# Expert routing tables rebuilt with fewer vector steps, transposed rows held in the `xn_sb` buffer, scatters delayed

A Trainium2 kernel in raw Bass, reviewed for correctness before it was run.

## The reference

~~~python
import numpy as np
import jax
import jax.numpy as jnp
def _softmax(x, axis=-1):
    return jax.nn.softmax(x, axis=axis)
def _gelu(x):
    return jax.nn.gelu(x, approximate=True)
def _silu(x):
    return jax.nn.silu(x)
def _sigmoid(x):
    return jax.nn.sigmoid(x)
def _layernorm(x, axis=-1, eps=1e-05):
    m = jnp.mean(x, axis=axis, keepdims=True)
    v = jnp.var(x, axis=axis, keepdims=True)
    return (x - m) / jnp.sqrt(v + eps)
def _scatter_add(tgt, idx, src, axis=0):
    return tgt.at[idx].add(src)
def _segment_sum(src, seg, n):
    return jax.ops.segment_sum(src, seg, n)
kernel_name = 'mk_recurrent_d1_jaxref_r8_e8dd9a'
def setup_inputs(seed: int=0):
    np.random.seed(seed)
    _w = jnp.asarray
    def _L0_attn_setup():
        import jax, jax.numpy as jnp
        import numpy as np
        N_EMBD = 128
        N_ATTN = 128
        N_HEAD = 16
        N_LAYER = 12
        LAYER_ID = 5
        CTX = 256
        BATCH = 8
        HEAD_SIZE = N_ATTN // N_HEAD
        K_CLAMP = 60.0
        K_EPS = 1e-16
        def _time_decay_init():
            first = 1
            f1 = 3.0 + (LAYER_ID - first) / (N_LAYER - 1 - first) * (1.2 - 3.0)
            f2 = 0.65 + (LAYER_ID - first) / (N_LAYER - 1 - first) * (0.4 - 0.65)
            if LAYER_ID == first:
                f1 += 0.5
            if LAYER_ID == N_LAYER - 2:
                f2 = 0.4
            if LAYER_ID == N_LAYER - 1:
                f2 = 0.37
            h = np.arange(N_HEAD, dtype=np.float64)
            decay_speed = np.power(f2, h / (N_HEAD - 1) * 7) * f1
            return np.log(decay_speed).astype(np.float32)[:, None]
        key = jax.random.key(seed)
        ks = jax.random.split(key, 5)
        x = jax.random.normal(ks[0], (BATCH, CTX, N_EMBD), dtype=jnp.float32)
        tm = np.ones((1, 1, N_EMBD), dtype=np.float32)
        tm[0, 0, :N_EMBD // 2] = 0.0
        scale = 0.02
        return {'x': x, 'time_decay': jnp.asarray(_time_decay_init()), 'time_first': jnp.full((N_HEAD, 1), np.log(0.3), dtype=jnp.float32), 'time_mix': jnp.asarray(tm), 'Wk': jax.random.normal(ks[1], (N_ATTN, N_EMBD), dtype=jnp.float32) * scale, 'Wv': jax.random.normal(ks[2], (N_ATTN, N_EMBD), dtype=jnp.float32) * scale, 'Wr': jax.random.normal(ks[3], (N_ATTN, N_EMBD), dtype=jnp.float32) * scale, 'Wo': jax.random.normal(ks[4], (N_EMBD, N_ATTN), dtype=jnp.float32) * scale}
    _L0_attn_in = _L0_attn_setup()
    def _L0_ffn_setup():
        import jax, jax.numpy as jnp
        import numpy as np
        B, T, D, H, E = (4, 256, 128, 512, 8)
        key = jax.random.key(seed)
        ks = jax.random.split(key, 7)
        x = jax.random.normal(ks[0], (B, T, D), dtype=jnp.float32)
        Wg = jax.random.normal(ks[1], (D, E), dtype=jnp.float32) / np.sqrt(D)
        bg = jax.random.normal(ks[2], (E,), dtype=jnp.float32) * 0.01
        W1 = jax.random.normal(ks[3], (E, D, H), dtype=jnp.float32) / np.sqrt(D)
        b1 = jax.random.normal(ks[4], (E, H), dtype=jnp.float32) * 0.01
        W2 = jax.random.normal(ks[5], (E, H, D), dtype=jnp.float32) / np.sqrt(H)
        b2 = jax.random.normal(ks[6], (E, D), dtype=jnp.float32) * 0.01
        return {'x': x, 'Wg': Wg, 'bg': bg, 'W1': W1, 'b1': b1, 'W2': W2, 'b2': b2}
    _L0_ffn_in = _L0_ffn_setup()
    _d = {'L0_attn_x': _L0_attn_in['x'], 'L0_attn_time_decay': _L0_attn_in['time_decay'], 'L0_attn_time_first': _L0_attn_in['time_first'], 'L0_attn_time_mix': _L0_attn_in['time_mix'], 'L0_attn_Wk': _L0_attn_in['Wk'], 'L0_attn_Wv': _L0_attn_in['Wv'], 'L0_attn_Wr': _L0_attn_in['Wr'], 'L0_attn_Wo': _L0_attn_in['Wo'], 'L0_ffn_Wg': _L0_ffn_in['Wg'], 'L0_ffn_bg': _L0_ffn_in['bg'], 'L0_ffn_W1': _L0_ffn_in['W1'], 'L0_ffn_b1': _L0_ffn_in['b1'], 'L0_ffn_W2': _L0_ffn_in['W2'], 'L0_ffn_b2': _L0_ffn_in['b2']}
    _x0 = _d['L0_attn_x']
    _d['L0_attn_x'] = jax.random.normal(jax.random.fold_in(jax.random.key(seed), 1), (2, 2048, 128), dtype=_x0.dtype)
    del _x0
    return _d
def reference(L0_attn_x, L0_attn_time_decay, L0_attn_time_first, L0_attn_time_mix, L0_attn_Wk, L0_attn_Wv, L0_attn_Wr, L0_attn_Wo, L0_ffn_Wg, L0_ffn_bg, L0_ffn_W1, L0_ffn_b1, L0_ffn_W2, L0_ffn_b2):
    def _L0_attn_ref(x, time_decay, time_first, time_mix, Wk, Wv, Wr, Wo):
        import jax, jax.numpy as jnp
        import numpy as np
        N_EMBD = 128
        N_ATTN = 128
        N_HEAD = 16
        N_LAYER = 12
        LAYER_ID = 5
        CTX = 256
        BATCH = 8
        HEAD_SIZE = N_ATTN // N_HEAD
        K_CLAMP = 60.0
        K_EPS = 1e-16
        def _time_decay_init():
            first = 1
            f1 = 3.0 + (LAYER_ID - first) / (N_LAYER - 1 - first) * (1.2 - 3.0)
            f2 = 0.65 + (LAYER_ID - first) / (N_LAYER - 1 - first) * (0.4 - 0.65)
            if LAYER_ID == first:
                f1 += 0.5
            if LAYER_ID == N_LAYER - 2:
                f2 = 0.4
            if LAYER_ID == N_LAYER - 1:
                f2 = 0.37
            h = np.arange(N_HEAD, dtype=np.float64)
            decay_speed = np.power(f2, h / (N_HEAD - 1) * 7) * f1
            return np.log(decay_speed).astype(np.float32)[:, None]
        B, T, C = x.shape
        H = time_decay.shape[0]
        D = Wk.shape[0] // H
        xs = jnp.pad(x, ((0, 0), (1, 0), (0, 0)))[:, :T]
        xm = x * time_mix + xs * (1.0 - time_mix)
        k = jnp.exp(jnp.minimum(xm @ Wk.T, K_CLAMP))
        v = xm @ Wv.T
        r = xm @ Wr.T
        kv = k * v
        lag = jnp.arange(T)[:, None] - jnp.arange(T)[None, :]
        dec = jnp.exp(time_decay[:, 0])[:, None, None]
        e = jnp.exp(-dec * jnp.maximum(lag - 1, 0).astype(jnp.float32))
        Wm = jnp.where(lag >= 1, e, 0.0)
        Wm = jnp.where(lag == 0, jnp.exp(time_first[:, 0])[:, None, None], Wm)
        kh = k.reshape(B, T, H, D)
        kvh = kv.reshape(B, T, H, D)
        wkv = jnp.einsum('htu,buhd->bthd', Wm, kvh).reshape(B, T, H * D)
        sum_k = jnp.einsum('htu,buhd->bthd', Wm, kh).reshape(B, T, H * D) + K_EPS
        rwkv = jax.nn.sigmoid(r) * wkv / sum_k
        return rwkv @ Wo.T
    def _L0_ffn_ref(x, Wg, bg, W1, b1, W2, b2):
        import jax, jax.numpy as jnp
        import numpy as np
        B, T, D, H, E = (4, 256, 128, 512, 8)
        gate_scores = x @ Wg + bg
        top1 = jnp.argmax(gate_scores, axis=-1)
        onehot = jax.nn.one_hot(top1, Wg.shape[-1], dtype=x.dtype)
        h = jax.nn.relu(jnp.einsum('btd,edh->beth', x, W1) + b1[None, :, None, :])
        y = jnp.einsum('beth,ehd->betd', h, W2) + b2[None, :, None, :]
        out = jnp.einsum('betd,bte->btd', y, onehot)
        return out
    x = L0_attn_x
    xn = _layernorm(x, axis=-1)
    s = _L0_attn_ref(xn, L0_attn_time_decay, L0_attn_time_first, L0_attn_time_mix, L0_attn_Wk, L0_attn_Wv, L0_attn_Wr, L0_attn_Wo)
    g = _silu(_L0_ffn_ref(xn, L0_ffn_Wg, L0_ffn_bg, L0_ffn_W1, L0_ffn_b1, L0_ffn_W2, L0_ffn_b2))
    x = x + s * g
    return x
_drawn_inputs = setup_inputs
def setup_inputs(seed=0):
    import zlib
    import numpy as np
    out = dict(_drawn_inputs(seed))
    spreads = {'L0_attn_time_first': (-1.2039728164672852, 0.6)}
    factors = {'L0_attn_time_decay': 8.0,
     'L0_attn_time_mix': 8.0,
     'L0_attn_Wk': 8.0,
     'L0_attn_Wv': 8.0,
     'L0_attn_Wr': 8.0,
     'L0_attn_Wo': 8.0,
     'L0_ffn_Wg': 8.0,
     'L0_ffn_bg': 8.0,
     'L0_ffn_W1': 8.0,
     'L0_ffn_b1': 44.604,
     'L0_ffn_W2': 8.0,
     'L0_ffn_b2': 200.0}
    for name, (base, spread) in spreads.items():
        noise = np.random.default_rng([zlib.crc32(name.encode()), seed]).standard_normal(out[name].shape)
        drawn = base * np.exp(spread * noise) if base else spread * noise
        out[name] = jnp.asarray(drawn.astype(out[name].dtype))
    for name, factor in factors.items():
        out[name] = (out[name] * factor).astype(out[name].dtype)
    return out
~~~

## The kernel before

This version passed the check below.

Parts that the change does not touch are left out, as marked.

~~~python
from contextlib import ExitStack
import concourse.bass as bass
from concourse import mybir
F32 = mybir.dt.float32
BF16 = mybir.dt.bfloat16
F16 = mybir.dt.float16
I32 = mybir.dt.int32
ALU = mybir.AluOpType
ACT = mybir.ActivationFunctionType
AX = mybir.AxisListType
P = 128
BATCH, T = 2, 2048
TOK = BATCH * T
NT = TOK // P
BLK = 512
TPB = BLK // P
NB = TOK // BLK
NBB = NB // BATCH
HEADS = 16
HEAD = P // HEADS
E = 8
HID = 512
HC = HID // P
RING = 8
OUT_RING = 8
HELD = 16
LAG = 2
DEEP = LAG + 1
W1_RING = 4
BATCHES = [(0, 1), (1, 2)] + [(n, n + 2) for n in range(2, NT, 2)]
BATCH_AT = {first: m for m, (first, end) in enumerate(BATCHES)}
BATCH_OF = [m for m, (first, end) in enumerate(BATCHES) for _ in range(first, end)]
SLOTS = NT + E - 1
TURNS = -(-SLOTS // RING)
NS = TURNS * RING
GROUP = 8
SPARE = NS * P
XLOADS = 8
STAT = 6
LN_EPS = 1e-5
K_EPS = 1e-16
K_CLAMP = 60.0
INV_AFTER = 2 * NBB
EARLY = 3 * NBB
LATE = BATCH * 3 * NBB - EARLY
EXP_AFTER = 9
WARM_UP = 46
TAYLOR = 9
SMALL_DECAY = 0.5
ROUND = 12582912.0
HALF_STEP = 127.0 / 256.0
BQ = E * HC
BK = 3 * BQ
class Steps:
    def __init__(self, eng, sem):
        self.eng, self.sem, self.n = eng, sem, 0
    def link(self, ins, meanwhile=None):
        ins.then_inc(self.sem, 1)
        self.n = self.n + 1
# ... lines 60 to 79 left out
def mixture_kernel(nc, x, time_decay, time_first, time_mix, Wk, Wv, Wr, Wo, Wg, bg, W1, b1, W2, b2, out):
    ctx = ExitStack()
    with ctx:
        def sb(name, shape, dt=F32):
            return ctx.enter_context(nc.sbuf_tensor(name, shape, dt))
        def bank(name):
            return ctx.enter_context(nc.psum_tensor(name, [P, BLK], F32))
        def sem(name):
            return ctx.enter_context(nc.semaphore(name))
        xn_rows = nc.dram_tensor("xn_rows", [TOK, P], F32).ap()
        g_rows = nc.dram_tensor("g_rows", [TOK + SPARE, P], F32).ap()
# ... lines 91 to 142 left out
        nbias = sb("nbias", [P, NT])
        lmax = sb("lmax", [P, NT])
        first = sb("first", [P, E])
        wsel = sb("wsel", [P, BATCH, NT // 2, E])
        wmax = sb("wmax", [P, NT])
        oh = sb("oh", [P, BATCH, E, NT // 2], BF16)
        cum = sb("cum", [P, BATCH, E, NT // 2], BF16)
        rsel = sb("rsel", [P, BATCH, E, NT // 2])
        rank = sb("rank", [P, NT])
        hi_up = sb("hi_up", [P, NT])
        lo_h = sb("lo_h", [P, NT, 2], F16)
        all_on = sb("all_on", [P, E * NT // 2])
        whole_up = sb("whole_up", [P, E])
        place_e = sb("place_e", [P, E])
        ends = sb("ends", [P, E])
        turn_at = sb("turn_at", [P, E])
        row_at = sb("row_at", [P, NT])
        rexp = sb("rexp", [P, NS + E - 1])
        tok1 = sb("tok1", [P, NS + E - 1])
        ranks_e = sb("ranks_e", [P, E])
        moved = sb("moved", [P, NS])
        late = sb("late", [P, NS])
        ttab = sb("ttab", [P, NS], I32)
        hi_h = sb("hi_h", [P, NT, 2], F16)
        iota_s = sb("iota_s", [P, NS])
        padrow = sb("padrow", [P, NS])
        iota_f = sb("iota_f", [P, P])
        iota_q = sb("iota_q", [P, P], F16)
        iota_sh = sb("iota_sh", [P, NT], F16)
        tokc = sb("tokc", [P, NT])
        tokc_h = sb("tokc_h", [P, NT, 2], F16)
        ohlo = sb("ohlo", [P, NT, P], F16)
        ohhi_hidif = sb("ohhi_hidif", [P, 2, NT, NT], F16)
        ohhi, is_hi = ohhi_hidif[:, 0, :, :], ohhi_hidif[:, 1, :, :]
        pad_f = sb("pad_f", [P, NS])
        gidx = sb("gidx", [P, NT], I32)
        sidx = sb("sidx", [P, NS], I32)
        lgT_f = lgT[:, :, :].rearrange("p b t -> p (b t)")
        ecmp, match, rcmp = (lgT_f[:, m * NS * E:m * NS * E + n * E].rearrange("p (n e) -> p n e", e=E)
                             for m, n in enumerate((NS, NS, NT)))
        esum = sb("esum", [P, NS])
        etab = sb("etab", [P, NS], I32)
        xg = [sb(f"xg{j}", [P, P]) for j in range(RING)]
        xgT = sb("xgT", [P, HELD, P])
        wgpad_f = wgpad[:, :, :].rearrange("p j c -> p (j c)")
        w1e = [sb(f"w1e{j}", [P, HID])[:, :] for j in range(2)] + [lgT_f[:, HID:2 * HID], wgpad_f[:, 0:HID]]
        gout = [sb(f"gout{j}", [P, P]) for j in range(OUT_RING)]
        z = sb("z", [P, 2, BLK + 1])
        zk, zkv = z[:, 0, :], z[:, 1, :]
        ohhi_f = ohhi_hidif[:, :, :, :].rearrange("p a n s -> p (a n s)").bitcast(F32)
        hidT = [ohhi_f[:, 0:HID], ohhi_f[:, HID:2 * HID], lgT_f[:, 0:HID]]
        xnT_f = xnT[:, :, :].rearrange("p b t -> p (b t)")
        rw = [xnT_f[:, m * BLK:(m + 1) * BLK] for m in range(NB)]
        ohlo_f = ohlo[:, :, :].rearrange("p n s -> p (n s)").bitcast(F32)
        den, rden, num, signum = (ohlo_f[:, m * BLK:(m + 1) * BLK] for m in range(4))
        psX, psH0, psH1, psT0, psT1, psY, psS, psG = [bank(f"ps{i}") for i in range(8)]
        psT = [psT0, psT1]
        psH = [psH0, psH1, psT0]
        psK = [psY, psH0, psH1]
        psL = [psH0, psH1]
        psB = [psG, psS]
        psR, psW = psX, psY
        ld_x = [sem(f"ld_x{j}") for j in range(XLOADS)]
        ld_proj = sem("ld_proj")
# ... lines 207 to 235 left out
        wg_ready = sem("wg_ready")
        ld_bg = sem("ld_bg")
        logits_ps = sem("logits_ps")
        lg_ready = sem("lg_ready")
        eps_ready = sem("eps_ready")
        gates = sem("gates")
        oh_ready = sem("oh_ready")
        rank_ps = sem("rank_ps")
        onehots = sem("onehots")
        inv_ps = sem("inv_ps")
        gidx_ready = sem("gidx_ready")
        idx_ready = sem("idx_ready")
        experts_ready = sem("experts_ready")
        kvr_ps = sem("kvr_ps")
        kvr_out = sem("kvr_out")
        gathered = [sem(f"gathered{j}") for j in range(RING)]
        scattered = [sem(f"scattered{j}") for j in range(OUT_RING)]
        xgT_ps = sem("xgT_ps")
        layer1_in = sem("layer1_in")
        w1e_in = [sem(f"w1e_in{m}") for m in range(W1_RING)]
        b1T_ps = sem("b1T_ps")
        b1T_ready = sem("b1T_ready")
        hid_ps = sem("hid_ps")
        hid_ready = sem("hid_ready")
        y_ps = sem("y_ps")
        g_ready = sem("g_ready")
# ... lines 262 to 271 left out
        NCONST = 17
        KVR = [(w, c) for b in range(BATCH) for w in range(3) for c in range(b * NBB, (b + 1) * NBB)]
        AFTER_KVR = {pair: m + 1 for m, pair in enumerate(KVR)}
        bank_of = lambda m: psK[m % 3] if m < EARLY else psS
        Y_BANK = [(psG, psY, psT1)[n % 3] for n in range(SLOTS)]
        Y_LAST = [max([m for m in range(n) if Y_BANK[m] is Y_BANK[n]], default=-1) for n in range(SLOTS)]
        S_BANK = [psS, psX] + [psH[n % DEEP] for n in range(SLOTS - DEEP, SLOTS)] + Y_BANK[SLOTS - DEEP:]
# ... lines 279 to 282 left out
        HALF = HN = NT // 2
        block = ctx.enter_context(nc.Block())
        @block.sync
        def _(sp):
            for j in range(XLOADS):
                tiles = slice(j * NT // XLOADS, (j + 1) * NT // XLOADS)
                sp.dma_start(x_sb[:, tiles, :], x_v[:, tiles, :]).then_inc(ld_x[j], 16)
            for t, w in enumerate((Wk, Wv, Wr, Wo)):
                sp.dma_start(wnat[:, t, :], w).then_inc(ld_proj, 16)
            sp.wait_ge(bias_clear, 1)
            for j in range(TPB):
                sp.dma_start(bgp[j * 32:j * 32 + E, :], bg.rearrange("(e o) -> e o", o=1)).then_inc(ld_bg, 16)
            sp.dma_start(b1_nat[:, :], b1.rearrange("e (c h) -> (e c) h", h=P)).then_inc(ld_bias, 16)
            for j in range(3):
                sp.dma_start(b2_nat[j * BQ:j * BQ + E, :], b2).then_inc(ld_bias, 16)
            sp.wait_ge(ld_small, 16 * 2)
            sp.wait_ge(ld_proj, 16 * 4)
            sp.wait_ge(ld_bias, 16 * 4)
            sp.dma_start(w1[:, :, :], W1.rearrange("e d h -> d e h")).then_inc(ld_w1, 16)
            sp.dma_start(w2[:, :, :], W2.rearrange("e (c p) d -> p (e c) d", p=P)).then_inc(ld_w2, 16)
            for b in range(BATCH):
                sp.wait_ge(xn_pool, NBB * (b + 1))
                sp.wait_ge(xn_dve, NBB * (b + 1))
                sp.wait_ge(xn_act, NBB * (b + 1))
                sp.dma_start(xn_v[:, b * HALF:(b + 1) * HALF, :],
                             xn_sb[:, b * HALF:(b + 1) * HALF, :]).then_inc(xn_stored, 16)
            sp.wait_ge(experts_ready, 1)
            sp.wait_ge(idx_ready, 1)
            sp.wait_ge(ld_w1, 16)
            experts = Picks(sp, "sp_expert", etab, E - 1)
            for n in range(SLOTS):
                experts.fetch_for(n)
                if n >= W1_RING:
                    sp.wait_ge(hid_ps, n - W1_RING + 1)
                sp.dma_start(w1e[n % W1_RING], w1[:, bass.ds(experts.of(n), 1), :].rearrange("p o h -> p (o h)")
                             ).then_inc(w1e_in[n % W1_RING], 16)
            for j in range(OUT_RING):
                sp.wait_ge(scattered[j], 16 * len(range(j, SLOTS, OUT_RING)))
            sp.wait_ge(rw_ready, NB)
            for c in range(NB):
                tiles = slice(c * TPB, (c + 1) * TPB)
                sp.dma_start(g_sb[:, tiles, :], g_v[:, tiles, :]).then_inc(g_loaded[c], 16)
            for c in range(NB):
                sp.wait_ge(out_dve, c + 1)
                sp.dma_start(out_v[:, c * TPB:(c + 1) * TPB, :],
                             g_sb[:, c * TPB:(c + 1) * TPB, :]).then_inc(stored, 16)
            sp.wait_ge(stored, 16 * NB)
        @block.gpsimd
        def _(pool):
# ... lines 332 to 335 left out
            step.link(g.memset(ident[:, :], 0.0))
            g.affine_select(out=ident[:, :], in_=ident[:, :], compare_op=ALU.not_equal, fill=1.0, base=0,
                            pattern=[[-1, P]], channel_multiplier=1).then_inc(consts, 1)
            g.memset(bgp[:, :], 0.0)
            g.memset(b2_nat[:, :], 0.0).then_inc(bias_clear, 1)
            step.link(g.memset(wgpad[:, :, :], 0.0))
            step.link(g.memset(before_q[:, :], 0.0))
            g.affine_select(out=before_q[:, :], in_=before_q[:, :], compare_op=ALU.is_gt, fill=-1.0 / P, base=0,
                            pattern=[[1, P]], channel_multiplier=-1).then_inc(consts, 1)
            g.memset(ones_q[:, :], 1.0 / P).then_inc(consts, 1)
            step.link(g.memset(keep[:, :], 1.0))
            g.memset(keep[:, :].rearrange("p (b k) -> p b k", b=BATCH)[:, :, 0], 0.0).then_inc(consts, 1)
            g.memset(all_on[:, :], 1.0).then_inc(consts, 1)
            g.memset(xnT[:, :, 0], 0.0).then_inc(consts, 1)
            for n in range(1, TAYLOR + 1):
                last = g.memset(minus_over_n[:, n - 1:n], -1.0 / n)
            last.then_inc(consts, 1)
            g.iota(first[:, :], pattern=[[-1, E]], base=E, channel_multiplier=0,
                   allow_small_or_imprecise_dtypes=True).then_inc(consts, 1)
            step.link(g.iota(iota_f[:, :], pattern=[[1, P]], base=0, channel_multiplier=0,
                             allow_small_or_imprecise_dtypes=True))
            g.tensor_scalar(iota_q[:, :], iota_f[:, :], -1.0 / P, None, ALU.mult).then_inc(consts, 1)
            step.link(g.iota(iota_s[:, :], pattern=[[1, NS]], base=0, channel_multiplier=0,
                             allow_small_or_imprecise_dtypes=True))
            g.tensor_copy(iota_sh[:, :], iota_s[:, 0:NT]).then_inc(consts, 1)
            g.iota(place_e[:, :], pattern=[[1, E]], base=1, channel_multiplier=0,
                   allow_small_or_imprecise_dtypes=True).then_inc(consts, 1)
            g.iota(ranks_e[:, :], pattern=[[-1, E]], base=E - 1, channel_multiplier=0,
                   allow_small_or_imprecise_dtypes=True).then_inc(consts, 1)
            step.link(g.iota(row_at[:, :], pattern=[[P, NT]], base=0, channel_multiplier=1,
                             allow_small_or_imprecise_dtypes=True))
            g.tensor_scalar(row_at[:, :], row_at[:, :], 1.0 / P, None, ALU.mult).then_inc(consts, 1)
            g.memset(rexp[:, :], -1.0).then_inc(consts, 1)
            g.memset(tok1[:, :], 0.0).then_inc(consts, 1)
            step.link(g.iota(tokc[:, :], pattern=[[P, NT]], base=-TOK // 2, channel_multiplier=1,
                             allow_small_or_imprecise_dtypes=True))
            g.tensor_copy(tokc_h[:, :, :], tokc[:, :].unsqueeze(2).to_broadcast([P, NT, 2])).then_inc(consts, 1)
            g.iota(padrow[:, :], pattern=[[P, NS]], base=TOK + 1, channel_multiplier=1,
                   allow_small_or_imprecise_dtypes=True).then_inc(consts, 1)
            g.memset(z[:, :, :], 0.0).then_inc(consts, 1)
            pool.wait_ge(ld_small, 16 * 2)
            g.tensor_copy(wgpad[:, :, 0:E], wg[:, :].unsqueeze(1).to_broadcast([P, TPB, E])).then_inc(wg_ready, 1)
            pool.wait_ge(dec_ready, 1)
            step.link(g.tensor_scalar(ydec[:, :], dec[:, :], SMALL_DECAY, None, ALU.min))
            g.tensor_scalar(small[:, :], dec[:, :], SMALL_DECAY, None, ALU.is_le)
            step.link(g.tensor_scalar(ytab[:, :], minus_over_n[:, :], ydec[:, 0:1], None, ALU.mult))
            g.tensor_scalar(large[:, :], small[:, :], -1.0, 1.0, ALU.mult, ALU.add)
            step.link(g.tensor_scalar(ser[:, :], ytab[:, TAYLOR - 1:TAYLOR], 1.0, None, ALU.add))
            for n in range(TAYLOR - 1, 0, -1):
                step.link(g.tensor_scalar(ser[:, :], ser[:, :], ytab[:, n - 1:n], 1.0, ALU.mult, ALU.add))
            g.tensor_tensor(ser[:, :], ser[:, :], small[:, :], ALU.mult)
            step.link(g.tensor_tensor(a_exp[:, :], a_exp[:, :], large[:, :], ALU.mult))
            g.tensor_tensor(a[:, :], a_exp[:, :], ser[:, :], ALU.add).then_inc(decay_ready, 1)
            for k in range(NB):
                if k % NBB == 0:
                    pool.wait_ge(ln_ready, k // NBB + 1)
                for j in range(2):
                    n = k * TPB + j
                    last = g.tensor_scalar(xn_sb[:, n, :], x_sb[:, n, :], rstd[:, n:n + 1], nbias[:, n:n + 1],
                                           ALU.mult, ALU.add)
                last.then_inc(xn_pool, 1)
            def gather(s):
                j = s % RING
                if s >= RING:
                    pool.wait_ge(xgT_ps, BATCH_OF[s - RING] + 1)
                g.indirect_dma_start(xg[j][:, :], None, xn_rows,
                                     bass.IndirectOffsetOnAxis(gidx[:, s:s + 1], 0)).then_inc(gathered[j], 16)
            def scatter(s):
                j = s % OUT_RING
                pool.wait_ge(g_ready, s + 1)
                g.indirect_dma_start(g_rows, bass.IndirectOffsetOnAxis(sidx[:, s:s + 1], 0), gout[j][:, :],
                                     None).then_inc(scattered[j], 16)
            pool.wait_ge(gidx_ready, 1)
            pool.wait_ge(xn_stored, 16 * BATCH)
            for s in range(RING):
                gather(s)
            pool.wait_ge(idx_ready, 1)
            for s in range(SLOTS):
                if s + RING < NT:
                    gather(s + RING)
                if s >= 2:
                    scatter(s - 2)
            scatter(SLOTS - 2)
            scatter(SLOTS - 1)
        @block.vector
        def _(dve):
            v = nc.vector
            step = Steps(dve, dve_step)
            with_stats, normalised = [0], [0]
            def stats_tile():
                n = with_stats[0]
                with_stats[0] += 1
                if n % (NT // XLOADS) == 0:
                    dve.wait_ge(ld_x[n // (NT // XLOADS)], 16)
                return v.bn_stats(stats[:, n, :], x_sb[:, n, :])
            def finish_stats(h, go_on):
                t = slice(h * HALF, (h + 1) * HALF)
                v.tensor_tensor(msum[:, t], stats[:, t, 1], stats[:, t, 4], ALU.add)
                step.link(v.tensor_tensor(mdif[:, t], stats[:, t, 1], stats[:, t, 4], ALU.subtract))
                v.tensor_tensor(var[:, t], stats[:, t, 2], stats[:, t, 5], ALU.add)
                step.link(v.scalar_tensor_tensor(out=newt[:, t], in0=mdif[:, t], scalar=0.25, in1=mdif[:, t],
                                                 op0=ALU.mult, op1=ALU.mult), go_on)
                v.scalar_tensor_tensor(out=var[:, t], in0=var[:, t], scalar=1.0 / P, in1=newt[:, t],
                                       op0=ALU.mult, op1=ALU.add).then_inc(var_ready, 1)
                go_on()
                go_on()
# ... lines 442 to 445 left out
                step.link(v.scalar_tensor_tensor(out=newt[:, t], in0=var[:, t], scalar=LN_EPS, in1=newt[:, t],
                                                 op0=ALU.add, op1=ALU.mult), go_on)
                step.link(v.tensor_scalar(newt[:, t], newt[:, t], -0.5, 1.5, ALU.mult, ALU.add), go_on)
                step.link(v.tensor_tensor(rstd[:, t], rstd[:, t], newt[:, t], ALU.mult), go_on)
                v.scalar_tensor_tensor(out=nbias[:, t], in0=msum[:, t], scalar=-0.5, in1=rstd[:, t],
# ... lines 451 to 454 left out
            def normalise_tile():
                n = own_tiles[normalised[0]]
                normalised[0] += 1
                v.tensor_scalar(xn_sb[:, n, :], x_sb[:, n, :], rstd[:, n:n + 1], nbias[:, n:n + 1],
                                ALU.mult, ALU.add).then_inc(xn_dve, 1)
            def normalise_first_half():
                if normalised[0] < len(own_tiles) // 2:
                    normalise_tile()
            def mix_shifted(k):
# ... lines 464 to 467 left out
                v.scalar_tensor_tensor(out=xmT[:, k * BLK:(k + 1) * BLK], in0=xnT[:, b, c * BLK:(c + 1) * BLK],
                                       scalar=omt[:, 0:1], in1=xmT[:, k * BLK:(k + 1) * BLK],
                                       op0=ALU.mult, op1=ALU.add).then_inc(xm_ready, 1)
            while with_stats[0] < HALF - TPB:
                stats_tile()
            dve.wait_ge(ld_small, 16 * 2)
            v.tensor_scalar(omt[:, :], tmix[:, :], -1.0, 1.0, ALU.mult, ALU.add).then_inc(omt_ready, 1)
            while with_stats[0] < HALF:
                last = stats_tile()
# ... lines 477 to 486 left out
            def pick_experts(h):
# ... lines 488 to 499 left out
                v.tensor_tensor_scan(cum[:, h, :, :].rearrange("p e n -> p (e n)"),
                                     all_on[:, :],
                                     oh[:, h, :, :].rearrange("p e n -> p (e n)"), 0.0,
                                     ALU.mult, ALU.add).then_inc(oh_ready, 1)
            def place_rows():
                dve.wait_ge(rank_ps, 1)
# ... lines 506 to 513 left out
                step.link(v.scalar_tensor_tensor(out=lo_h[:, :, :], in0=hi_up[:, :].unsqueeze(2).to_broadcast([P, NT, 2]),
                                                 scalar=ROUND, in1=rank[:, :].unsqueeze(2).to_broadcast([P, NT, 2]),
                                                 op0=ALU.subtract, op1=ALU.subtract))
            pairs = lambda a: a.rearrange("p (j two) -> p j two", two=2).unsqueeze(1)
            grid_of = lambda a: a.rearrange("p n (j two) -> p n j two", two=2)
            def rows_onehot(n0, n1):
                shape = [P, n1 - n0, P // 2, 2]
                return v.tensor_tensor(grid_of(ohlo[:, n0:n1, :]), pairs(iota_q[:, :]).to_broadcast(shape),
                                       lo_h[:, n0:n1, :].unsqueeze(2).to_broadcast(shape), ALU.is_equal)
            def split_bias():
                dve.wait_ge(ld_bias, 16 * 4)
                step.link(v.tensor_copy(b2_part[:, 0, :], b2_nat[:, :]))
                step.link(v.tensor_tensor(b2_rest[:, 0, :], b2_nat[:, :], b2_part[:, 0, :], ALU.subtract))
                step.link(v.tensor_copy(b2_part[:, 1, :], b2_rest[:, 0, :]))
                step.link(v.tensor_tensor(b2_rest[:, 1, :], b2_rest[:, 0, :], b2_part[:, 1, :], ALU.subtract))
                step.link(v.tensor_copy(b2_part[:, 2, :], b2_rest[:, 1, :]))
                for j in range(3):
# ... lines 531 to 543 left out
            shape = [P, NT, NT // 2, 2]
            step.link(v.tensor_tensor(grid_of(is_hi), pairs(iota_sh[:, :]).to_broadcast(shape),
                                      hi_h[:, :, :].unsqueeze(2).to_broadcast(shape), ALU.is_equal))
            v.tensor_tensor(grid_of(ohhi), grid_of(is_hi), tokc_h[:, :, :].unsqueeze(2).to_broadcast(shape), ALU.mult)
            rows_onehot(0, HN).then_inc(onehots, 1)
            rows_onehot(HN, HN + HN // 2).then_inc(onehots, 1)
            rows_onehot(HN + HN // 2, NT).then_inc(onehots, 1)
            def diagonal(a):
                return bass.AP(a, 0, [[NS + E - 1, P], [1, NS], [1, E]])
            def cap_keys(b):
                here = slice(b * T, (b + 1) * T)
                dve.wait_ge(kvr_out, AFTER_KVR[0, (b + 1) * NBB - 1])
                v.tensor_scalar(kT[:, here], kT[:, here], K_CLAMP, None, ALU.min).then_inc(k_capped, 1)
            v.tensor_copy(ends[:, :], psR[:, NT * E:NT * E + E])
            step.link(v.tensor_scalar(whole_up[:, :], psR[:, NT * E:NT * E + E], -HALF_STEP, ROUND, ALU.add, ALU.add))
            step.link(v.tensor_scalar(turn_at[:, :], whole_up[:, :], ROUND, float(NT - 1), ALU.subtract, ALU.min))
            step.link(v.tensor_tensor(turn_at[:, :], turn_at[:, :], place_e[:, :], ALU.add))
            step.link(v.tensor_tensor(ecmp[:, :, :], iota_s[:, :].unsqueeze(2).to_broadcast([P, NS, E]),
                                      turn_at[:, :].unsqueeze(1).to_broadcast([P, NS, E]), ALU.is_ge))
            step.link(v.tensor_reduce(esum[:, :], ecmp[:, :, :], AX.X, ALU.add))
            dve.wait_ge(inv_ps, 1)
            inv = psG[:, 0:NT]
            v.tensor_scalar(gidx[:, :], inv, float(TOK // 2), None, ALU.add).then_inc(gidx_ready, 1)
            v.tensor_scalar(etab[:, :], esum[:, :], float(E - 1), None, ALU.min)
            step.link(v.tensor_tensor(moved[:, :], iota_s[:, :], esum[:, :], ALU.subtract))
            step.link(v.tensor_scalar(late[:, :], moved[:, :], float(HELD), float(HELD), ALU.is_ge, ALU.mult))
            v.tensor_tensor(ttab[:, :], moved[:, :], late[:, :], ALU.subtract).then_inc(experts_ready, 1)
            v.tensor_scalar(tok1[:, E - 1:E - 1 + NT], inv, float(TOK // 2 + 1), None, ALU.add)
            step.link(v.tensor_tensor(rcmp[:, :, :], row_at[:, :].unsqueeze(2).to_broadcast([P, NT, E]),
                                      ends[:, :].unsqueeze(1).to_broadcast([P, NT, E]), ALU.is_ge))
            step.link(v.tensor_reduce(rexp[:, E - 1:E - 1 + NT], rcmp[:, :, :], AX.X, ALU.add))
            step.link(v.tensor_tensor(match[:, :, :], diagonal(rexp), ranks_e[:, :].unsqueeze(1).to_broadcast([P, NS, E]),
                                      ALU.is_equal))
            step.link(v.tensor_tensor(match[:, :, :], match[:, :, :], diagonal(tok1), ALU.mult))
            step.link(v.tensor_reduce(moved[:, :], match[:, :, :], AX.X, ALU.add))
            step.link(v.scalar_tensor_tensor(out=pad_f[:, :], in0=moved[:, :], scalar=0.0, in1=padrow[:, :],
                                             op0=ALU.is_equal, op1=ALU.mult))
            v.scalar_tensor_tensor(out=sidx[:, :], in0=moved[:, :], scalar=-1.0, in1=pad_f[:, :],
                                   op0=ALU.add, op1=ALU.add).then_inc(idx_ready, 1)
            cap_keys(0)
            mix_shifted(5)
            mix_shifted(6)
            mix_shifted(7)
            def attend(q):
                here = slice(q * BLK, (q + 1) * BLK)
                half_a, half_b = slice(0, BLK // 2), slice(BLK // 2, BLK)
                decay = a[:, 0:1].to_broadcast([P, BLK])
                n0 = step.n
                CARRY, KV, SCAN_K, SCAN_KV, DEN, NUM, RDEN_A, SIGNUM, RDEN_B = range(1, 10)
                v.tensor_scalar(z[:, :, 0:1], z[:, :, BLK:BLK + 1], keep[:, q:q + 1], None,
                                ALU.mult).then_inc(dve_step, 1)
                dve.wait_ge(kvr_out, AFTER_KVR[1, q])
                v.tensor_tensor(vT[:, here], kT[:, here], vT[:, here], ALU.mult).then_inc(dve_step, 1)
                dve.wait_ge(dve_step, n0 + CARRY)
                v.tensor_tensor_scan(zk[:, 1:BLK + 1], decay, kT[:, here], zk[:, 0:1],
                                     ALU.mult, ALU.add).then_inc(dve_step, 1)
                dve.wait_ge(dve_step, n0 + KV)
                v.tensor_tensor_scan(zkv[:, 1:BLK + 1], decay, vT[:, here], zkv[:, 0:1],
                                     ALU.mult, ALU.add).then_inc(dve_step, 1)
                dve.wait_ge(dve_step, n0 + SCAN_K)
                dve.wait_ge(kef_ready, q + 1)
                v.tensor_tensor(den[:, :], kef[:, here], zk[:, 0:BLK], ALU.add).then_inc(dve_step, 1)
                dve.wait_ge(dve_step, n0 + SCAN_KV)
                v.scalar_tensor_tensor(out=num[:, :], in0=vT[:, here], scalar=ef[:, 0:1],
                                       in1=zkv[:, 0:BLK], op0=ALU.mult, op1=ALU.add).then_inc(dve_step, 1)
                dve.wait_ge(dve_step, n0 + DEN)
                v.reciprocal(rden[:, half_a], den[:, half_a]).then_inc(dve_step, 1)
                dve.wait_ge(dve_step, n0 + NUM)
                dve.wait_ge(kvr_out, AFTER_KVR[2, q])
                v.scalar_tensor_tensor(out=signum[:, :], in0=rT[:, here], scalar=1.0, in1=num[:, :],
                                       op0=ALU.add, op1=ALU.mult).then_inc(dve_step, 1)
                v.reciprocal(rden[:, half_b], den[:, half_b]).then_inc(dve_step, 1)
                dve.wait_ge(dve_step, n0 + SIGNUM)
# ... lines 617 to 628 left out
            for c in range(NB + 1):
# ... lines 630 to 635 left out
                if c:
                    cols = slice((c - 1) * TPB, c * TPB)
                    dve.wait_ge(prod_ready, c)
                    v.tensor_tensor(g_sb[:, cols, :], g_sb[:, cols, :], x_sb[:, cols, :],
                                    ALU.add).then_inc(out_dve, 1)
        @block.scalar
        def _(act):
            s = nc.scalar
            act.dma_start(tdec[:, :], time_decay.to_broadcast([HEADS, HEAD])).then_inc(ld_dec, 16)
            act.dma_start(tfir[:, :], time_first.to_broadcast([HEADS, HEAD])).then_inc(ld_dec, 16)
            act.dma_start(tmix[:, :], time_mix.rearrange("a b d -> d (a b)")).then_inc(ld_small, 16)
            act.dma_start(wg[:, :], Wg).then_inc(ld_small, 16)
# ... lines 648 to 711 left out
            def scale_k(q):
# ... lines 713 to 715 left out
                s.activation(kef[:, here], kT[:, here], ACT.Copy, bias=K_EPS, scale=ef[:, 0:1]
                             ).then_inc(kef_ready, 1)
            experts = Picks(act, "act_expert", etab, E - 1)
            def copy_xgT(m):
                first, end = BATCHES[m]
                act.wait_ge(xgT_ps, m + 1)
                s.copy(xgT[:, first % HELD:first % HELD + end - first, :].rearrange("p n t -> p (n t)"),
                       psX[:, 0:(end - first) * P]).then_inc(layer1_in, 1)
            def relu(n):
                act.wait_ge(hid_ps, n + 1)
                for c in range(HC):
                    cols = slice(c * P, (c + 1) * P)
                    last = s.activation(hidT[n % DEEP][:, cols], psH[n % DEEP][:, cols], ACT.Relu,
                                        bias=b1T[:, bass.ds(experts.of(n) * HC + c, 1)])
                last.then_inc(hid_ready, 1)
# ... lines 731 to 745 left out
                copy_kvr(m)
                if m < NBB - 1:
                    mix_here(NBB + 1 + m)
            s.activation(sqrt_eps[:, :], eps[:, :], ACT.Exp)
            for m in range(INV_AFTER, EARLY):
                if m == EARLY - 1:
                    copy_xgT(0)
                copy_kvr(m)
            exp_k(0)
            scale_k(0)
            exp_k(1)
            act.wait_ge(experts_ready, 1)
            act.wait_ge(idx_ready, 1)
            act.wait_ge(b1T_ready, 1)
            act.wait_ge(inv_ps, 1)
            act.wait_ge(xn_stored, 16 * BATCH)
            experts.fetch_for(0)
            for n in range(SLOTS):
                if n + 1 in BATCH_AT:
                    copy_xgT(BATCH_AT[n + 1])
                relu(n)
                if n < LATE:
                    copy_kvr(EARLY + n)
                if n < NBB - 2:
                    exp_k(n + 2)
# ... lines 771 to 778 left out
                experts.fetch_for(n + GROUP // 2)
            for n in range(SLOTS - LAG, SLOTS):
                copy_y(n)
            s.activation(sqrt_eps[:, :], eps[:, :], ACT.Silu)
# ... lines 783 to 787 left out
        def _(pe):
            t = nc.tensor
            pe.wait_ge(ones_ready, 1)
            for m in range(WARM_UP):
                t.matmul(psS[:, :], ones[:, :], ones[:, 0:1].to_broadcast([P, BLK]), start=True, stop=True)
            pe.wait_ge(consts, NCONST)
            def transposes(k):
# ... lines 795 to 816 left out
            def ranks():
                EN = E * NT // 2
# ... lines 819 to 888 left out
            def layer1(n):
                pe.wait_ge(layer1_in, BATCH_OF[min(n, NT - 1)] + 1)
                pe.wait_ge(w1e_in[n % W1_RING], 16 * (n // W1_RING + 1))
                for c in range(HC):
                    cols = slice(c * P, (c + 1) * P)
                    last = t.matmul(psH[n % DEEP][:, cols], w1e[n % W1_RING][:, cols],
                                    xgT[:, bass.ds(held.of(n), 1), :].rearrange("p o t -> p (o t)"),
                                    start=True, stop=True)
                last.then_inc(hid_ps, 1)
            def layer2(n):
# ... lines 899 to 904 left out
                for c in range(HC):
                    cols = slice(c * P, (c + 1) * P)
                    last = t.matmul(Y_BANK[n][:, 0:P], hidT[n % DEEP][:, cols],
                                    w2[:, bass.ds(e * HC + c, 1), :].rearrange("p o d -> p (o d)"),
                                    start=False, stop=c == HC - 1)
                last.then_inc(y_ps, 1)
            def project(q):
# ... lines 912 to 916 left out
                elif q > NB - 1 - DEEP:
                    pe.wait_ge(g_ready, SLOTS - NB + q + 1)
                for j in range(TPB):
                    last = t.matmul(S_BANK[q][:, j * P:(j + 1) * P], rw[q][:, j * P:(j + 1) * P], wT[:, 3, :],
                                    start=True, stop=True)
                last.then_inc(s_ps, 1)
            experts = Picks(pe, "pe_expert", etab, E - 1)
            held = Picks(pe, "pe_held", ttab, HELD - 1)
            for m in range(INV_AFTER, EARLY):
                kvr(m)
            transpose_rows(0)
            pe.wait_ge(experts_ready, 1)
            pe.wait_ge(bias_ready, 1)
            pe.wait_ge(sel_ready, 3)
            pe.wait_ge(ld_w2, 16)
            experts.fetch_for(0)
            held.fetch_for(0)
            for n in range(SLOTS):
                if n + 1 in BATCH_AT:
                    transpose_rows(BATCH_AT[n + 1])
                if n < 2:
                    pe.wait_ge(kvr_out, EARLY - 1 + n)
                if n == LAG:
                    pe.wait_ge(idx_ready, 1)
                layer1(n)
                if n < LATE:
                    kvr(EARLY + n)
                if n >= LAG:
                    layer2(n - LAG)
                experts.fetch_for(n + GROUP // 2)
                held.fetch_for(n + GROUP // 2)
            for n in range(SLOTS - LAG, SLOTS):
                layer2(n)
            for q in range(NB):
                project(q)
_INS = ['L0_attn_x', 'L0_attn_time_decay', 'L0_attn_time_first', 'L0_attn_time_mix', 'L0_attn_Wk', 'L0_attn_Wv',
        'L0_attn_Wr', 'L0_attn_Wo', 'L0_ffn_Wg', 'L0_ffn_bg', 'L0_ffn_W1', 'L0_ffn_b1', 'L0_ffn_W2', 'L0_ffn_b2']
def kernel(**inputs):
# ... lines 955 to 960 left out
    for name in _INS:
        arr = _np.ascontiguousarray(inputs[name])
        arrays[f"in_{name}"] = arr
        args.append(nc.dram_tensor(f"in_{name}", arr.shape, _mybir.dt.from_np(arr.dtype), kind="ExternalInput").ap())
    args.append(nc.dram_tensor("out_x", (BATCH, T, P), F32, kind="ExternalOutput").ap())
# ... lines 966 to 969 left out
~~~

## The change

The change shortens the path from the expert counts to the first expert matmul. The turn table is built from one `iota` comparison against the cumulative ends, and the expert and held-tile tables are published before the scatter indices are finished. Keeping all 32 transposed row tiles in the now idle `xn_sb` removes the 16-tile ring. The space this frees gives every weight buffer and the third hidden buffer its own memory, so the sync and scalar engines no longer wait for `idx_ready`. Scatters lag by five slots so that they do not hold back gathers.

~~~diff
--- before.py
+++ after.py
@@ -22,9 +22,10 @@
 HID = 512
 HC = HID // P
 RING = 8
 OUT_RING = 8
-HELD = 16
+HELD = NT
+SCATTER_LAG = 5
 LAG = 2
 DEEP = LAG + 1
 W1_RING = 4
 BATCHES = [(0, 1), (1, 2)] + [(n, n + 2) for n in range(2, NT, 2)]
@@ -151,18 +152,15 @@
         rank = sb("rank", [P, NT])
         hi_up = sb("hi_up", [P, NT])
         lo_h = sb("lo_h", [P, NT, 2], F16)
         all_on = sb("all_on", [P, E * NT // 2])
-        whole_up = sb("whole_up", [P, E])
-        place_e = sb("place_e", [P, E])
+        turn = sb("turn", [P, NS, E - 1])
         ends = sb("ends", [P, E])
-        turn_at = sb("turn_at", [P, E])
         row_at = sb("row_at", [P, NT])
         rexp = sb("rexp", [P, NS + E - 1])
         tok1 = sb("tok1", [P, NS + E - 1])
         ranks_e = sb("ranks_e", [P, E])
         moved = sb("moved", [P, NS])
-        late = sb("late", [P, NS])
         ttab = sb("ttab", [P, NS], I32)
         hi_h = sb("hi_h", [P, NT, 2], F16)
         iota_s = sb("iota_s", [P, NS])
         padrow = sb("padrow", [P, NS])
@@ -182,16 +180,15 @@
                              for m, n in enumerate((NS, NS, NT)))
         esum = sb("esum", [P, NS])
         etab = sb("etab", [P, NS], I32)
         xg = [sb(f"xg{j}", [P, P]) for j in range(RING)]
-        xgT = sb("xgT", [P, HELD, P])
-        wgpad_f = wgpad[:, :, :].rearrange("p j c -> p (j c)")
-        w1e = [sb(f"w1e{j}", [P, HID])[:, :] for j in range(2)] + [lgT_f[:, HID:2 * HID], wgpad_f[:, 0:HID]]
+        xgT = xn_sb
+        w1e = [sb(f"w1e{j}", [P, HID])[:, :] for j in range(W1_RING)]
         gout = [sb(f"gout{j}", [P, P]) for j in range(OUT_RING)]
         z = sb("z", [P, 2, BLK + 1])
         zk, zkv = z[:, 0, :], z[:, 1, :]
         ohhi_f = ohhi_hidif[:, :, :, :].rearrange("p a n s -> p (a n s)").bitcast(F32)
-        hidT = [ohhi_f[:, 0:HID], ohhi_f[:, HID:2 * HID], lgT_f[:, 0:HID]]
+        hidT = [ohhi_f[:, 0:HID], ohhi_f[:, HID:2 * HID], sb("hidT2", [P, HID])[:, :]]
         xnT_f = xnT[:, :, :].rearrange("p b t -> p (b t)")
         rw = [xnT_f[:, m * BLK:(m + 1) * BLK] for m in range(NB)]
         ohlo_f = ohlo[:, :, :].rearrange("p n s -> p (n s)").bitcast(F32)
         den, rden, num, signum = (ohlo_f[:, m * BLK:(m + 1) * BLK] for m in range(4))
@@ -244,9 +241,11 @@
         onehots = sem("onehots")
         inv_ps = sem("inv_ps")
         gidx_ready = sem("gidx_ready")
         idx_ready = sem("idx_ready")
+        turns_ready = sem("turns_ready")
         experts_ready = sem("experts_ready")
+        held_ready = sem("held_ready")
         kvr_ps = sem("kvr_ps")
         kvr_out = sem("kvr_out")
         gathered = [sem(f"gathered{j}") for j in range(RING)]
         scattered = [sem(f"scattered{j}") for j in range(OUT_RING)]
@@ -306,9 +305,8 @@
                 sp.wait_ge(xn_act, NBB * (b + 1))
                 sp.dma_start(xn_v[:, b * HALF:(b + 1) * HALF, :],
                              xn_sb[:, b * HALF:(b + 1) * HALF, :]).then_inc(xn_stored, 16)
             sp.wait_ge(experts_ready, 1)
-            sp.wait_ge(idx_ready, 1)
             sp.wait_ge(ld_w1, 16)
             experts = Picks(sp, "sp_expert", etab, E - 1)
             for n in range(SLOTS):
                 experts.fetch_for(n)
@@ -357,9 +355,9 @@
             g.tensor_scalar(iota_q[:, :], iota_f[:, :], -1.0 / P, None, ALU.mult).then_inc(consts, 1)
             step.link(g.iota(iota_s[:, :], pattern=[[1, NS]], base=0, channel_multiplier=0,
                              allow_small_or_imprecise_dtypes=True))
             g.tensor_copy(iota_sh[:, :], iota_s[:, 0:NT]).then_inc(consts, 1)
-            g.iota(place_e[:, :], pattern=[[1, E]], base=1, channel_multiplier=0,
+            g.iota(turn[:, :, :], pattern=[[1, NS], [-1, E - 1]], base=0, channel_multiplier=0,
                    allow_small_or_imprecise_dtypes=True).then_inc(consts, 1)
             g.iota(ranks_e[:, :], pattern=[[-1, E]], base=E - 1, channel_multiplier=0,
                    allow_small_or_imprecise_dtypes=True).then_inc(consts, 1)
             step.link(g.iota(row_at[:, :], pattern=[[P, NT]], base=0, channel_multiplier=1,
@@ -409,15 +407,13 @@
             pool.wait_ge(xn_stored, 16 * BATCH)
             for s in range(RING):
                 gather(s)
             pool.wait_ge(idx_ready, 1)
-            for s in range(SLOTS):
+            for s in range(SLOTS + SCATTER_LAG):
                 if s + RING < NT:
                     gather(s + RING)
-                if s >= 2:
-                    scatter(s - 2)
-            scatter(SLOTS - 2)
-            scatter(SLOTS - 1)
+                if s >= SCATTER_LAG:
+                    scatter(s - SCATTER_LAG)
         @block.vector
         def _(dve):
             v = nc.vector
             step = Steps(dve, dve_step)
@@ -553,22 +549,18 @@
             def cap_keys(b):
                 here = slice(b * T, (b + 1) * T)
                 dve.wait_ge(kvr_out, AFTER_KVR[0, (b + 1) * NBB - 1])
                 v.tensor_scalar(kT[:, here], kT[:, here], K_CLAMP, None, ALU.min).then_inc(k_capped, 1)
-            v.tensor_copy(ends[:, :], psR[:, NT * E:NT * E + E])
-            step.link(v.tensor_scalar(whole_up[:, :], psR[:, NT * E:NT * E + E], -HALF_STEP, ROUND, ALU.add, ALU.add))
-            step.link(v.tensor_scalar(turn_at[:, :], whole_up[:, :], ROUND, float(NT - 1), ALU.subtract, ALU.min))
-            step.link(v.tensor_tensor(turn_at[:, :], turn_at[:, :], place_e[:, :], ALU.add))
-            step.link(v.tensor_tensor(ecmp[:, :, :], iota_s[:, :].unsqueeze(2).to_broadcast([P, NS, E]),
-                                      turn_at[:, :].unsqueeze(1).to_broadcast([P, NS, E]), ALU.is_ge))
-            step.link(v.tensor_reduce(esum[:, :], ecmp[:, :, :], AX.X, ALU.add))
+            step.link(v.tensor_scalar(ends[:, :], psR[:, NT * E:NT * E + E], NT - 0.5, None, ALU.min))
+            v.tensor_tensor(ecmp[:, :, 0:E - 1], turn[:, :, :], ends[:, 0:E - 1].unsqueeze(1).to_broadcast([P, NS, E - 1]),
+                            ALU.is_gt).then_inc(turns_ready, 1)
             dve.wait_ge(inv_ps, 1)
             inv = psG[:, 0:NT]
             v.tensor_scalar(gidx[:, :], inv, float(TOK // 2), None, ALU.add).then_inc(gidx_ready, 1)
-            v.tensor_scalar(etab[:, :], esum[:, :], float(E - 1), None, ALU.min)
-            step.link(v.tensor_tensor(moved[:, :], iota_s[:, :], esum[:, :], ALU.subtract))
-            step.link(v.tensor_scalar(late[:, :], moved[:, :], float(HELD), float(HELD), ALU.is_ge, ALU.mult))
-            v.tensor_tensor(ttab[:, :], moved[:, :], late[:, :], ALU.subtract).then_inc(experts_ready, 1)
+            dve.wait_ge(turns_ready, 1)
+            step.link(v.tensor_reduce(esum[:, :], ecmp[:, :, 0:E - 1], AX.X, ALU.add))
+            v.tensor_copy(etab[:, :], esum[:, :]).then_inc(experts_ready, 1)
+            v.tensor_tensor(ttab[:, :], iota_s[:, :], esum[:, :], ALU.subtract).then_inc(held_ready, 1)
             v.tensor_scalar(tok1[:, E - 1:E - 1 + NT], inv, float(TOK // 2 + 1), None, ALU.add)
             step.link(v.tensor_tensor(rcmp[:, :, :], row_at[:, :].unsqueeze(2).to_broadcast([P, NT, E]),
                                       ends[:, :].unsqueeze(1).to_broadcast([P, NT, E]), ALU.is_ge))
             step.link(v.tensor_reduce(rexp[:, E - 1:E - 1 + NT], rcmp[:, :, :], AX.X, ALU.add))
@@ -754,9 +746,8 @@
             exp_k(0)
             scale_k(0)
             exp_k(1)
             act.wait_ge(experts_ready, 1)
-            act.wait_ge(idx_ready, 1)
             act.wait_ge(b1T_ready, 1)
             act.wait_ge(inv_ps, 1)
             act.wait_ge(xn_stored, 16 * BATCH)
             experts.fetch_for(0)
@@ -929,8 +920,9 @@
             pe.wait_ge(bias_ready, 1)
             pe.wait_ge(sel_ready, 3)
             pe.wait_ge(ld_w2, 16)
             experts.fetch_for(0)
+            pe.wait_ge(held_ready, 1)
             held.fetch_for(0)
             for n in range(SLOTS):
                 if n + 1 in BATCH_AT:
                     transpose_rows(BATCH_AT[n + 1])
~~~

## The check

The check is the build for the chip, then a run in the instruction-level simulator with its race detector on. The run must end, and the outputs must be finite and agree with the reference within bounds. The ways it can end:

A. it passes
B. a data race: two accesses to the same memory (SBUF, PSUM or DRAM) that nothing orders, a PSUM bank conflict among them
C. a semaphore race: a wait that different increments can meet, or an increment or clear that is not ordered with a wait and can change what the wait sees
D. deadlock or hang: instructions wait on each other for ever, whether the build finds the cycle, the simulator stops, or the run times out
E. NaN or inf turns up in an output or on the way
F. wrong values: finite, but they differ from the reference by more than the check allows
G. a read of memory that was never written or still holds another tile's data, or an access out of bounds
H. the build refuses the kernel: no space, an operand or instruction that the hardware rules do not allow, or a check of the builder such as low-precision accumulation
I. the chip stops the program with an error

## The review, before the run

Sizes: NT=32, E=8, SLOTS=39, NS=40, HELD=32.

**`xgT = xn_sb`.** ACT's `copy_xgT` now overwrites normalised rows. The first one runs before ACT's own `xn_stored` wait. It does wait on `xgT_ps`, which PE raises after the gathered rows arrive. Pool gathers only after `pool.wait_ge(xn_stored, 16 * BATCH)`, and 32 means both store DMAs have finished. PE's earlier reads of `xn_sb` precede `transpose_rows(0)` in its own program. With 32 tiles no slot is reused. `layer1_in` orders each write before its read. Safe.

**`w1e`, `hidT`.** All four `w1e` buffers are separate, and reuse waits on `hid_ps`. `hidT[2]` is separate too, so nothing in the expert loop overlays `ecmp`, `match` or `rcmp` any more. `hidT[0:2]` still overlay the one-hots, guarded by `act.wait_ge(inv_ps, 1)`. Removing `idx_ready` from SP and ACT is sound. ACT's `exp_k(0)` also depends on `cap_keys(0)`, which follows `idx_ready` on DVE.

**PSUM.** `psG` holds `inv` until `tok1` is written. It is next written by `layer2(0)`, after PE's retained `idx_ready` wait. `psR` is `psX`. The read into `ends` is linked before `gidx_ready`, which precedes the gathers and the row transposes.

**Counts.** `turn` takes over the `consts` increment of `place_e`, so NCONST stays 17. `turns_ready`, `experts_ready` and `held_ready` each get one increment and are waited for at 1. The pool loop makes 44 trips and issues scatters 0 to 38. `copy_y(n)` needs scatter n-8, issued in trip n-3, which waits only on earlier work. No cycle was found.

**Space.** The 8 KiB `xgT` goes. About 7.1 KiB per partition arrives (two `w1e`, `hidT2`, `turn`).

**Turn table.** The old code used s >= min(floor(end),31)+e+1. The new code uses s-e > min(end,31.5). For integer s-e these agree. Dropping expert 7 affects only unused slot 39, where `ttab` becomes 39-7=32, one past HELD-1. That matters only if `Picks`, which is not shown, checks a value that is never used.

**Least trusted place: `ends`.** It used to be a plain copy of PSUM, with the clip applied only to `turn_at`. Now the stored value is clipped: `v.tensor_scalar(ends[:, :], psR[...], NT - 0.5, None, ALU.min)`. A second reader still uses all eight columns: `rcmp` compares `row_at >= ends`, and its sum `rexp` is the expert of each sorted row.

These are cumulative inclusive ends in units of 128 rows, so `ends[7]` is exactly 4096/128 = 32. The largest `row_at` is 31 + 127/128 = 31.992. Unclipped, column 7 never counts and `rexp` stays within 0 to 7.

Clipped, column 7 is 31.5. In tile 31, partition 64 has `row_at` = 31.5, and partitions 64 to 127 all satisfy `is_ge`. No end exceeds 31.5 now, so all eight comparisons hold for these rows and `rexp` is 8, for any input.

`match` compares `rexp` with `ranks_e`, which holds only 7 down to 0, so these 64 rows match in no slot. `moved` is then 0, `pad_f` takes `padrow`, and `sidx` points at or beyond TOK. The results of the last 64 sorted tokens go to the spare region of `g_rows`.

The 64 real rows of those tokens in `g_rows` are never written in any shown line. SP waits for all scatters, which do complete, and loads every row into `g_sb`. The unwritten rows are NaN in the simulator. They pass through the product and the residual add into 64 token rows of the output. If that DRAM read as zeros instead, those tokens would come out as plain x, which is wrong but finite.

The gather side uses `gidx` from `inv`, so it is unaffected.

Chances: A 4%, B 3%, C 1%, D 2%, E 66%, F 11%, G 9%, H 2%, I 2%.

Forecast: E.

## The result

The version produced NaN or inf.

~~~text
NonfiniteError: g_rows has 1408 nan elements, 2.1484375%
~~~

## The repair

A later version passed the same check. Against the failing version:

~~~diff
--- before.py
+++ after.py
@@ -149,18 +149,19 @@
         oh = sb("oh", [P, BATCH, E, NT // 2], BF16)
         cum = sb("cum", [P, BATCH, E, NT // 2], BF16)
         rsel = sb("rsel", [P, BATCH, E, NT // 2])
         rank = sb("rank", [P, NT])
         hi_up = sb("hi_up", [P, NT])
         lo_h = sb("lo_h", [P, NT, 2], F16)
         all_on = sb("all_on", [P, E * NT // 2])
         turn = sb("turn", [P, NS, E - 1])
         ends = sb("ends", [P, E])
+        ends_in = sb("ends_in", [P, E])
         row_at = sb("row_at", [P, NT])
         rexp = sb("rexp", [P, NS + E - 1])
         tok1 = sb("tok1", [P, NS + E - 1])
         ranks_e = sb("ranks_e", [P, E])
         moved = sb("moved", [P, NS])
         ttab = sb("ttab", [P, NS], I32)
         hi_h = sb("hi_h", [P, NT, 2], F16)
         iota_s = sb("iota_s", [P, NS])
         padrow = sb("padrow", [P, NS])
@@ -544,20 +545,21 @@
             rows_onehot(0, HN).then_inc(onehots, 1)
             rows_onehot(HN, HN + HN // 2).then_inc(onehots, 1)
             rows_onehot(HN + HN // 2, NT).then_inc(onehots, 1)
             def diagonal(a):
                 return bass.AP(a, 0, [[NS + E - 1, P], [1, NS], [1, E]])
             def cap_keys(b):
                 here = slice(b * T, (b + 1) * T)
                 dve.wait_ge(kvr_out, AFTER_KVR[0, (b + 1) * NBB - 1])
                 v.tensor_scalar(kT[:, here], kT[:, here], K_CLAMP, None, ALU.min).then_inc(k_capped, 1)
-            step.link(v.tensor_scalar(ends[:, :], psR[:, NT * E:NT * E + E], NT - 0.5, None, ALU.min))
-            v.tensor_tensor(ecmp[:, :, 0:E - 1], turn[:, :, :], ends[:, 0:E - 1].unsqueeze(1).to_broadcast([P, NS, E - 1]),
+            v.tensor_copy(ends[:, :], psR[:, NT * E:NT * E + E])
+            step.link(v.tensor_scalar(ends_in[:, :], psR[:, NT * E:NT * E + E], NT - 0.5, None, ALU.min))
+            v.tensor_tensor(ecmp[:, :, 0:E - 1], turn[:, :, :], ends_in[:, 0:E - 1].unsqueeze(1).to_broadcast([P, NS, E - 1]),
                             ALU.is_gt).then_inc(turns_ready, 1)
             dve.wait_ge(inv_ps, 1)
             inv = psG[:, 0:NT]
             v.tensor_scalar(gidx[:, :], inv, float(TOK // 2), None, ALU.add).then_inc(gidx_ready, 1)
             dve.wait_ge(turns_ready, 1)
             step.link(v.tensor_reduce(esum[:, :], ecmp[:, :, 0:E - 1], AX.X, ALU.add))
             v.tensor_copy(etab[:, :], esum[:, :]).then_inc(experts_ready, 1)
             v.tensor_tensor(ttab[:, :], iota_s[:, :], esum[:, :], ALU.subtract).then_inc(held_ready, 1)
             v.tensor_scalar(tok1[:, E - 1:E - 1 + NT], inv, float(TOK // 2 + 1), None, ALU.add)
~~~

## Which parts matter

Each of these was run through the same check:

- only the part of the repair at lines 158 to 158 (from `row_at = sb("row_at", [P, NT])`) of the failing version: produced NaN or inf, as before

## Why

**The fault.** The failing version stores a clipped value in `ends`: `step.link(v.tensor_scalar(ends[:, :], psR[:, NT * E:NT * E + E], NT - 0.5, None, ALU.min))`. Before the change `ends` was a plain `v.tensor_copy` from `psR`, and the limit was applied only to `turn_at`. The clip suits the new turn comparison, which needs integer `s - e` to compare as if the end stopped at tile 31. But `ends` has a second reader, `rcmp`, that the change left alone.

**The arithmetic.**
1. `rcmp` tests `row_at >= ends` over all eight columns, and the sum of the eight results goes into `rexp` as the expert of each sorted row. `row_at` is row/128, so its largest value is 4095/128 = 31.992.
2. The last cumulative end is 4096/128 = 32. Unclipped, that column never counts, so `rexp` stays within 0 to 7.
3. Clipped, no end exceeds `NT - 0.5` = 31.5. Sorted rows 4032 to 4095 have `row_at` of 31.5 or more, so all eight comparisons hold and `rexp` is 8 for 64 rows.
4. `match` compares `rexp` with `ranks_e`, an `iota` running from 7 down to 0. The value 8 matches in no slot, so `moved` stays 0 for those rows.
5. With `moved` equal to 0, `pad_f` takes `padrow` and `sidx` becomes `padrow - 1`, which is TOK or more. The scatter sends those rows to the spare part of `g_rows`.
6. All scatters complete, so the sync engine goes on to load `g_v` into `g_sb`. The token rows that should have received those 64 results were never written, and the simulator fills such memory with NaN.

**The message.** 1408 elements are 11 rows of 128. 1408 is 2.1484375% of 65536, which is 512 × 128, the size of one `g_v[:, tiles, :]` load of `TPB` = 4 tiles. So the message fits one block load that found 11 unwritten rows. An even spread of 64 rows over the 8 blocks would give 8 each. Which block was reported, and that the total is 64, are not printed; the 64 comes from the arithmetic.

**The repair.** It gives the two readers separate buffers.
- `v.tensor_copy(ends[:, :], psR[:, NT * E:NT * E + E])` restores the unclipped ends that `rcmp` reads. This removes the fault: `rexp` is again at most 7, and every real row gets its token's index.
- The clipped value moves to `ends_in`, and the `ecmp` comparison reads `ends_in[:, 0:E - 1]`, so the turn table computes what it did in the failing version.
- `ends_in = sb("ends_in", [P, E])` only declares the buffer. Run alone, it produced NaN or inf as before. Two of the three other lines name it, and the four together are the repair that passed.

This is a cure and not a silencing: nothing pre-fills `g_rows` or skips the load. The later version also agreed with the reference.

The repair leaves alone the move of `xgT` into `xn_sb`, the separate `w1e` buffers and `hidT[2]`, the scatter lag and the earlier `experts_ready`. They are not part of the fault.

## On a chip

Yes: the wrong `sidx` values follow from the arithmetic in the code, so on a chip the results of the last 64 sorted tokens would also go to the spare rows, and the output for those tokens would be built from whatever the unwritten rows of `g_rows` held. The NaN itself comes from the simulator's fill; what a chip's DRAM would hold there rests on nothing shown.

## The review in hindsight

The review named the cause and the letter. The deciding step was to look for every reader of the buffer whose contents had changed: "A second reader still uses all eight columns: `rcmp` compares `row_at >= ends`". It had already shown that the clip was right for the turn table, and did not let that settle the matter. It then put numbers in: 31.5 against 31.992, `rexp` of 8, and no 8 in `ranks_e`.

It followed the wrong index through `pad_f` and `sidx` to rows that nothing writes. One detail came out earlier than it wrote: it carried the NaN "through the product and the residual add into 64 token rows of the output", while the tool named `g_rows` itself.

## What to carry to other kernels

When a change folds a clamp or rounding into a stored intermediate to save a step, list every reader of that buffer and test each with the extreme value. Here the clamp was right for the turn table, which reads seven columns, and wrong for the row table, which reads all eight. Where a one-hot match falls through to a padding address, an index one past the range raises no error when it is computed. Here it showed up later, as rows of the destination that nothing wrote.
